# A change to a kernel

A Trainium2 kernel in raw Bass. Each change is traced through the code before it is run; then its result is given, and at the end why.

## The inputs

From the reference program:

~~~python
kernel_name = 'mk_gnn_preln_d2_gnn_r32_b66fb5'
~~~

The reference program's inputs, by name, type and shape:

~~~text
x: float32 [625, 256]
src: int32 [10625]
dst: int32 [10625]
edge_weight: float32 [10625]
L0_gnn_W0: float32 [512, 256]
L0_gnn_b0: float32 [256]
L0_gnn_W1: float32 [512, 256]
L0_gnn_b1: float32 [256]
L0_gnn_W2: float32 [512, 256]
L0_gnn_b2: float32 [256]
L0_gnn_Wf: float32 [1024, 256]
L0_gnn_bf: float32 [256]
L1_gnn_W: float32 [256, 256]
L1_gnn_bias: float32 [256]
L1_gnn_gamma: float32 [256]
L1_gnn_beta: float32 [256]
~~~

## The kernel

This version passes the check below. Parts that the changes do not touch are left out, as marked.

~~~python
from contextlib import ExitStack
import itertools
import math
import concourse.bass as bass
from concourse import mybir
F32 = mybir.dt.float32
F32R = mybir.dt.float32r
BF16 = mybir.dt.bfloat16
F16 = mybir.dt.float16
I32 = mybir.dt.int32
U8 = mybir.dt.uint8
ALU = mybir.AluOpType
ACT = mybir.ActivationFunctionType
AX = mybir.AxisListType
P = 128
NODES = 625
EDGES = 10625
D = 256
KF = D // P
LAYERS = 3
NB = 5
BLK = NODES // NB
EP = 125
TILES = EDGES // EP
PER = TILES // NB
NODES_E = NODES + 1
HALVES = ((0, 312), (312, NODES_E))
KINDS = 4
WINDOW = 28
MARGIN = 10
RING = 36
PAIRS = (PER + 1) // 2
OH = (NB - 1) * BLK + P
# ... lines 34 to 44 stand in the diff
    c, j = divmod(t, PER)
# ... lines 46 to 52 stand in the diff
def window_pieces(r):
    out = []
    for t in range(TILES):
        base = window_base(t)
        first, end = window_range(t)
        lo, hi = max(first, BLK * r), min(end, BLK * (r + 1))
        if lo < hi:
            out.append((t, lo - base, lo - BLK * r, hi - lo))
# ... lines 61 to 63 left out
class Steps:
    def __init__(self, eng, sem):
        self.eng, self.sem, self.n = eng, sem, 0
    def add(self, ins):
        self.n += 1
        ins.then_inc(self.sem, 1)
        return self.n
    def wait(self, n=None):
        self.eng.wait_ge(self.sem, self.n if n is None else n)
class Groups:
    def __init__(self, filled, banks):
        self.filled, self.banks = filled, banks
        self.index, self.bank, self.read, self.earlier = {}, {}, {}, {}
        self.last = {b: None for b in range(len(banks))}
        self.turn = 0
    def plan(self, names, read, first, banks=None):
        for i, name in enumerate(names):
            b = banks[i] if banks and banks[i] is not None else self.spare[self.turn % len(self.spare)]
            self.turn += not banks or banks[i] is None
            self.index[name] = len(self.index)
            self.bank[name], self.read[name] = self.banks[b], (read, first + i)
            self.earlier[name], self.last[b] = self.last[b], name
    def wait_free(self, eng, name):
        if self.earlier[name] is not None:
            eng.wait_ge(*self.read[self.earlier[name]])
    def wait_filled(self, eng, name):
        eng.wait_ge(self.filled, self.index[name] + 1)
def gnn_kernel(nc, x, src, dst, edge_weight, W0, b0, W1, b1, W2, b2, Wf, bf, W4, b4, gamma, beta, out):
    with ExitStack() as ctx:
        def psum(name, shape, dt):
            return ctx.enter_context(nc.psum_tensor(name, shape, dt))
        def sem(name):
            return ctx.enter_context(nc.semaphore(name))
        arena_base = (nc.sbuf_base + 31) // 32 * 32
        arena_top = [0]
        def size(shape, dt):
# ... lines 100 to 103 left out
        def sb(name, shape, dt):
            t = nc.alloc_sbuf_tensor_at(name, shape, dt, offset=arena_base + arena_top[0])
            arena_top[0] += size(shape, dt)
            return t
# ... lines 108 to 116 left out
        degree_f = sb("degree_f", [P, P], F32)
        node_id = sb("node_id", [EP, OH], F16)
        zeros_bf = sb("zeros_bf", [EP, P], BF16)
        ident_bf = sb("ident_bf", [TILES, TILES], BF16)
        pair_id = sb("pair_id", [EP, WINDOW, 2], F16)
        base_id = sb("base_id", [EP, NB, 18], F32)
        flag = sb("flag", [1, 1], I32)
        eps = sb("eps", [P, 1], F32)
        root_table = sb("root_table", [1, 1], F32)
        edge_rows_i = sb("edge_rows_i", [TILES, 2, EP], I32)
        edge_rows = sb("edge_rows", [TILES, 2, EP], F32)
        weight_rows = sb("weight_rows", [TILES, EP], F32)
# ... lines 129 to 135 stand in the diff
        dev = sb("dev", [EP, NB, PER], F32)
        dev_max = sb("dev_max", [EP, 1], F32)
        worst = sb("worst", [1, 1], F32)
        distance = sb("distance", [EP, IDS], F16)
        counts = sb("counts", [P, NB, NODES_E], F32R)
        parts = sb("parts", [BLK, NB, NB, KINDS - 1, BLK], F32)
        x_in = sb("x_in", [BLK, NB, D], F32)
        bf_all = sb("bf_all", [P, D], F32)
# ... lines 144 to 150 left out
        h0_t = sb("h0_t", [P, KF, NODES_E], F32)
        u_hi = sb("u_hi", [BLK, NB, D], F32R)
        u_lo = sb("u_lo", [BLK, NB, D], F32R)
        own = sb("own", [P, KF, NODES_E], F32)
        RAW = 3
        raw = [sb(f"raw{i}", [P, 2 * KF, D], F32) for i in range(RAW)]
        wf0 = sb("wf0", [P, KF, D], F32)
        wd = [None] + [[sb(f"wd{l}_{s}", [P, KF, D], F32R) for s in ("hi", "lo")] for l in range(1, LAYERS)]
        wb = [None] + [[sb(f"wb{l}_{s}", [P, KF, D], F32R) for s in ("hi", "lo")] for l in range(1, LAYERS)]
# ... lines 160 to 168 left out
        src_hot = sb("src_hot", [EP, RING, OH], BF16)
        windows0 = arena_top[0]
        dst_hot = sb("dst_hot", [EP, NB, KINDS, PAIRS, WINDOW, 2], BF16)
# ... lines 172 to 187 left out
        bank = [psum(f"bank{i}", [P, 512], F32) for i in range(8)]
        built = [bank[i][:, :].rearrange("p (k n) -> p k n", k=KINDS) for i in range(NB)]
        edges_loaded = sem("edges_loaded")
        edge_weights_loaded = sem("edge_weights_loaded")
        vecs_loaded = sem("vecs_loaded")
        x_loaded = sem("x_loaded")
        bias_loaded = sem("bias_loaded")
        wf0_loaded = sem("wf0_loaded")
        raw_loaded = [sem(f"raw_loaded{i}") for i in range(RAW)]
        ident_ready = sem("ident_ready")
# ... lines 198 to 203 stand in the diff
        edge_cols_ready = sem("edge_cols_ready")
        row_parts_ready = sem("row_parts_ready")
        parts_ready = sem("parts_ready")
# ... lines 207 to 209 left out
        weighted_windows_ready = sem("weighted_windows_ready")
        dev_ready = sem("dev_ready")
        flag_ready = sem("flag_ready")
        src_hot_vector = sem("src_hot_vector")
# ... lines 214 to 231 left out
        h0_t_ready = sem("h0_t_ready")
# ... lines 233 to 235 left out
        w_lo_vector = sem("w_lo_vector")
        filled = sem("filled")
        h_hi_ready = sem("h_hi_ready")
        h_lo_ready = sem("h_lo_ready")
        u_hi_ready = sem("u_hi_ready")
        u_lo_ready = sem("u_lo_ready")
# ... lines 242 to 261 left out
        out_stored = sem("out_stored")
        QUADS = [(f, h) for h in range(2) for f in range(KF)]
        AGG = [(f, h) for f in range(KF) for h in range(2)]
# ... lines 265 to 270 stand in the diff
        Y_GROUPS = [[(0, b) for b in range(4)], [(0, 4)], [(1, 0), (1, 1)], [(1, 2), (1, 3), (1, 4)]]
        groups = Groups(filled, bank)
        groups.spare = (5, 6, 7)
        groups.plan(["edges"], edge_cols_ready, 1)
        groups.plan(["parts"], weight_parts_ready, 1)
# ... lines 276 to 282 stand in the diff
        groups.plan([("cnt", 1)], has_edge_ready, 2, banks=(7,))
        groups.plan([("z", 0, 0), ("z", 0, 1)], z_read, 1, banks=(0, 1))
        groups.plan([("cnt", 2)], has_edge_ready, 3, banks=(5,))
        groups.plan([("z", 0, 2), ("z", 0, 3)], z_read, 3, banks=(2, 3))
        groups.plan([("head", 0, b) for b in range(NB)], x1_added, 1, banks=(4, 6, 7, 0, 1))
        wt_reads = 1
        for l in range(1, LAYERS):
            groups.plan([("u", l, b) for b in range(NB)], u_lo_ready, NB * l + 1,
                        banks=(5, 2, 3, 4, 6) if l == 1 else (5, 6, 7, 4, 0))
            groups.plan([("own", l, q) for q in range(4)], own_masked, 4 * l + 1, banks=(7, 5, 4, 6))
            groups.plan([("wt", i) for i in WT_TURNS[l]], weights_t_lo, wt_reads, banks=(7, 5, 4, 6, 7))
# ... lines 294 to 299 left out
        rows = lambda w: w.rearrange("(c p) n -> p c n", p=P)
# ... lines 301 to 308 left out
        HI_WB1, HI_WD1, HI_WF1, HI_WB2, HI_WD2, HI_WF23, HI_W4 = range(1, 8)
        block = ctx.enter_context(nc.Block())
        @block.sync
        def _(sp):
            sp.dma_start(edge_rows_i[:, 0, :], src.rearrange("(t p) -> t p", p=EP)).then_inc(edges_loaded, 16)
            sp.dma_start(edge_rows_i[:, 1, :], dst.rearrange("(t p) -> t p", p=EP)).then_inc(edges_loaded, 16)
            sp.wait_ge(edges_loaded, 32)
            for i, (to, source, loaded, freed) in enumerate(raw_plan):
                if freed:
                    sp.wait_ge(*freed)
                sp.dma_start(to[:, 0:source.shape[1], :], source).then_inc(loaded, 16)
                if i == 0:
# ... lines 321 to 323 left out
                    sp.dma_start(bf_all[:, :], bf.rearrange("(a d) -> a d", a=1).broadcast_to([P, D])).then_inc(bias_loaded, 16)
# ... lines 325 to 332 left out
        def _(pool):
            step = Steps(pool, pool_steps)
            step.add(pool.memset(ident[:, :], 0.0))
            step.wait()
            pool.affine_select(out=ident[:, :], in_=ident[:, :], compare_op=ALU.not_equal, fill=1.0,
                               base=0, pattern=[[-1, P]], channel_multiplier=1).then_inc(ident_ready, 1)
            pool.iota(base_id[:, :, :].rearrange("p c (a b) -> p c a b", b=3),
                      [[BLK, NB], [22, 6], [7, 3]], base=-MARGIN, channel_multiplier=0,
                      allow_small_or_imprecise_dtypes=True).then_inc(constants_ready, 1)
            pool.wait_ge(ident_ready, 1)
            pool.tensor_copy(ident_bf[:, :], ident[0:TILES, 0:TILES]).then_inc(constants_ready, 1)
# ... lines 344 to 367 stand in the diff
            def sum_weights(r):
                pool.wait_ge(parts_copied, NB * (r + 1))
                part = parts[:, r, :, :, :]
                step.add(pool.tensor_tensor(part[:, :, 1, :], part[:, :, 1, :], part[:, :, 2, :], ALU.add))
                step.wait()
                pool.tensor_tensor(part[:, :, 0, :], part[:, :, 0, :], part[:, :, 1, :],
                                   ALU.add).then_inc(weights_summed, 1)
            def mask_own_0(h):
                a, e = HALVES[h]
                pool.wait_ge(has_edge_ready, 2 + h)
                for f in range(KF):
# ... lines 379 to 385 stand in the diff
            mask_own_0(0)
            pool.wait_ge(block_built, NB * NB)
            pool.memset(weights_hi[:, :, NODES:NODES_E].bitcast(F32), 0.0)
            pool.memset(weights_lo[:, :, NODES:NODES_E].bitcast(F32), 0.0).then_inc(weights_padded, 1)
            mask_own_0(1)
            pool.wait_ge(u_lo_ready, NB + 1)
            low_part(HI_WB2, wb[2][1][:, :, :], raw[2][:, KF:2 * KF, :], wb[2][0][:, :, :])
            low_part(HI_WD2, wd[2][1][:, :, :], raw[2][:, 0:KF, :], wd[2][0][:, :, :])
            sum_weights(2)
            low_part(HI_WF23, wf23_lo[:, :, :], raw[1][:, :, :], wf23_hi[:, :, :])
            pool.wait_ge(u_lo_ready, 2 * NB + 1)
            sum_weights(3)
            sum_weights(4)
            low_part(HI_W4, w4[1][:, :, :], raw[2][:, 0:KF, :], w4[0][:, :, :])
# ... lines 400 to 405 stand in the diff
            def moments_of(b):
                step.add(dve.bn_stats(stats[0:BLK, b, :], x_in[:, b, :]))
            def variances(blocks):
                for b in blocks:
                    step.wait(step.n - len(blocks) + 1 if b == blocks[0] else None)
                    last = dve.bn_aggr(moments[0:BLK, b, :], stats[0:BLK, b, :])
                last.then_inc(variance_ready, 1)
            def scale_shift(blocks, ready):
                stds[0] += 1
                dve.wait_ge(std_ready, stds[0])
                lo, hi = blocks[0], blocks[-1] + 1
                step.add(dve.reciprocal(rstd[0:BLK, lo:hi], rstd[0:BLK, lo:hi]))
                step.wait()
# ... lines 419 to 437 stand in the diff
            def plain_window(c):
                ids = pair_id[:, :, :].unsqueeze(1).to_broadcast([EP, PAIRS, WINDOW, 2])
                at = rel[:, c, :].rearrange("p (a b) -> p a b", b=2).unsqueeze(2).to_broadcast([EP, PAIRS, WINDOW, 2])
# ... lines 441 to 451 stand in the diff
                                      ALU.is_equal).then_inc(src_hot_vector, 1)
            def difference(l):
# ... lines 454 to 476 stand in the diff
                if t == VECS_AT:
                    groups.wait_filled(dve, "vecs")
                    dve.wait_ge(constants_ready, 4)
                    dve.tensor_copy(vecs[:, :], groups.bank["vecs"][:, 0:6 * KF]).then_inc(vecs_ready, 1)
                    dve.tensor_copy(degree_r[:, :], degree_f[:, :]).then_inc(degree_ready, 1)
                if t % PER == PER - 2 and t // PER + 1 < NB:
# ... lines 483 to 494 stand in the diff
                    dve.tensor_reduce(dev_max[:, :], dev[:, :, :].rearrange("p c j -> p (c j)"), AX.X, ALU.max,
                                      apply_absolute_value=True).then_inc(dev_ready, 1)
                if t == FLAG_AT:
                    groups.wait_filled(dve, "dev")
                    step.add(dve.tensor_reduce(worst[:, :], groups.bank["dev"][0:1, 0:EP], AX.X, ALU.max))
                    step.wait()
# ... lines 501 to 504 left out
            def low_part(n_hi, lo, source, hi):
                dve.wait_ge(w_hi, n_hi)
                dve.tensor_tensor(lo, source, hi.bitcast(F32), ALU.subtract).then_inc(w_lo_vector, 1)
# ... lines 508 to 519 left out
            def add_head(l, b):
                if l == LAYERS - 1 and b == 0:
                    dve.wait_ge(xb_ready, 1)
                groups.wait_filled(dve, ("head", l, b))
# ... lines 524 to 541 stand in the diff
                for r in range(NB):
                    with dve.Fori(0, TILES) as t:
                        dve.wait_ge(slow_slot_free, t + (TILES * r + 1))
                        dve.tensor_scalar(slow_src, node_id[:, 0:IDS], edge_cols[:, 0, bass.ds(t, 1)], None, ALU.is_equal)
                        ids = node_id[:, BLK * r:BLK * (r + 1)]
                        at = edge_cols[:, 1, bass.ds(t, 1)]
                        dve.tensor_scalar(slow_dst[:, 0, :], ids, at, None, ALU.is_equal)
                        for k in range(3):
                            ins = dve.tensor_scalar(slow_dst[:, k + 1, :], ids, at, parts_f[:, k, bass.ds(t, 1)],
                                                    ALU.is_equal, ALU.mult)
                        ins.then_inc(slow_slot_ready, 1)
                    for s in range(NB):
                        dve.wait_ge(slow_built, NB * r + s + 1)
                        at = slice(BLK * r, BLK * (r + 1))
                        dve.tensor_copy(counts[0:rows_of(s), s, at], built[s][0:rows_of(s), 0, 0:BLK]).then_inc(slow_counts, 1)
# ... lines 557 to 562 left out
                        dve.tensor_tensor(counts_lo[0:rows_of(s), s, at], built[s][0:rows_of(s), 0, 0:BLK],
                                          counts[0:rows_of(s), s, at].bitcast(F32), ALU.subtract).then_inc(slow_copied, 1)
                dve.memset(counts_lo[:, :, NODES:NODES_E].bitcast(F32), 0.0).then_inc(slow_copied, 1)
# ... lines 566 to 568 left out
                    dve.tensor_scalar(inv_count[:, cols], c, 1.0, None, ALU.max).then_inc(slow_bounded, 1)
                    dve.wait_ge(slow_bounded, i + 1)
                    dve.reciprocal(inv_count[:, cols], inv_count[:, cols]).then_inc(slow_rows, 1)
                dve.wait_ge(slow_rows, 2)
# ... lines 573 to 578 stand in the diff
                if len(pairs) == 1:
                    return b[0:BLK, 0:BLK], t[:, r, BLK * s:BLK * (s + 1)]
                if pairs[1][0] == r:
                    return b[0:BLK, 0:4 * BLK], t[:, r, BLK * s:BLK * (s + 4)]
                return b[0:BLK, 0:4 * BLK].rearrange("p (r n) -> p r n", r=4), t[:, r:r + 4, BLK * s:BLK * (s + 1)]
            def z_step(l, q):
# ... lines 585 to 590 left out
                dve.tensor_tensor(pre_t[:, f, a:e], groups.bank[("z", l, q)][:, 0:e - a], inv_count[:, a:e],
                                  ALU.mult).then_inc(z_read, 1)
                dve.wait_ge(z_read, n)
                dve.wait_ge(own_masked, n)
                dve.tensor_tensor(pre_t[:, f, a:e], pre_t[:, f, a:e], own[:, f, a:e], ALU.add).then_inc(z_ready, 1)
            def h_low(l, q):
# ... lines 597 to 599 left out
                dve.scalar_tensor_tensor(out=h_lo[l + 1][:, f, a:e], in0=pre_t[:, f, a:e], scalar=0.0,
                                         in1=h_hi[l + 1][:, f, a:e].bitcast(F32), op0=ALU.max,
                                         op1=ALU.subtract).then_inc(h_lo_ready, 1)
            turned_count = [0]
            def turned_low(i):
# ... lines 605 to 607 left out
                dve.tensor_tensor(lo, p, turned(i, weights_hi)[1].bitcast(F32), ALU.subtract).then_inc(weights_t_lo, 1)
            def own_term(l, q):
# ... lines 610 to 614 left out
                dve.scalar_tensor_tensor(out=own[:, f, a:e], in0=groups.bank[("own", l, q)][:, 0:e - a],
                                         scalar=vecs[:, KF * l + f:KF * l + f + 1], in1=has_edge[:, a:e],
                                         op0=ALU.add, op1=ALU.mult).then_inc(own_masked, 1)
            for l in range(LAYERS):
# ... lines 619 to 625 left out
                if l == LAYERS - 1:
                    dve.wait_ge(bias_loaded, 16)
                    dve.wait_ge(x1_added, NB * l)
                    dve.tensor_tensor(x_in[:, :, :], x_in[:, :, :],
                                      bf_all[0:BLK, :].unsqueeze(1).to_broadcast([BLK, NB, D]),
                                      ALU.add).then_inc(xb_ready, 1)
# ... lines 632 to 645 left out
            def h4_low(b):
                step.add(dve.tensor_scalar(h4_rows[:, b, :], x_in[:, b, :], rstd[0:BLK, b:b + 1],
                                           shift[0:BLK, b:b + 1], ALU.mult, ALU.add))
                step.wait()
                dve.wait_ge(h4_hi_ready, b + 1)
                dve.scalar_tensor_tensor(out=u_lo[:, b, :], in0=h4_rows[:, b, :], scalar=0.0,
                                         in1=u_hi[:, b, :].bitcast(F32), op0=ALU.max,
                                         op1=ALU.subtract).then_inc(h4_lo_ready, 1)
            def s_low(q):
# ... lines 655 to 657 left out
                dve.tensor_tensor(s_lo[:, f, a:e], groups.bank[("s", q)][:, 0:e - a], s_hi[:, f, a:e].bitcast(F32),
                                  ALU.subtract).then_inc(s_lo_ready, 1)
# ... lines 660 to 662 left out
            first, second, third = LN_PARTS
# ... lines 664 to 690 left out
            for f in range(KF):
# ... lines 692 to 695 left out
                step.wait()
# ... lines 697 to 701 left out
                step.wait()
                step.add(dve.tensor_tensor(shift[:, f:f + 1], vec(3, f), shift[:, f:f + 1], ALU.subtract))
                step.wait()
# ... lines 705 to 707 left out
                step.wait()
                dve.scalar_tensor_tensor(out=shift[:, f:f + 1], in0=shift[:, f:f + 1], scalar=rstd[:, f:f + 1],
                                         in1=vec(5, f), op0=ALU.mult, op1=ALU.add)
                dve.tensor_tensor(scale[:, f:f + 1], rstd[:, f:f + 1], vec(4, f), ALU.mult).then_inc(bn_ready, 1)
            for i, pairs in enumerate(Y_GROUPS):
# ... lines 713 to 716 left out
                dve.tensor_tensor(o, o, groups.bank[("y", i)][0:BLK, 0:P * n].rearrange("p (b d) -> p b d", b=n),
                                  ALU.add).then_inc(out_ready, 1)
        @block.scalar
        def _(act):
            act.dma_start(weight_rows[:, :], edge_weight.rearrange("(t p) -> t p", p=EP)).then_inc(edge_weights_loaded, 16)
            x_rows = x.rearrange("(b p) d -> p b d", p=BLK)
            act.dma_start(x_in[0:FULL, :, :], x_rows[0:FULL]).then_inc(x_loaded, 16)
            act.dma_start(x_in[FULL:BLK, :, :], x_rows[FULL:BLK]).then_inc(x_loaded, 16)
            copy = lambda o, i: nc.scalar.activation(o, i, ACT.Copy)
# ... lines 726 to 731 stand in the diff
                nc.scalar.activation(o, variance, ACT.Sqrt, bias=eps[0:o.shape[0], :]).then_inc(std_ready, 1)
            def high_part(o, i):
                copy(o, i).then_inc(w_hi, 1)
            tiles_made = [0]
            def source_tile(t):
                if tiles_made[0]:
                    act.wait_ge(src_hot_scalar, tiles_made[0])
                tiles_made[0] += 1
                nc.scalar.activation(distance[:, :], node_id[:, 0:IDS], ACT.Abs, bias=edge_cols[:, 0, t:t + 1],
                                     scale=-1.0).then_inc(distance_ready, 1)
# ... lines 742 to 750 stand in the diff
                    a, e = HALVES[h]
                    groups.wait_filled(act, ("own", l, q))
# ... lines 753 to 759 stand in the diff
                groups.wait_filled(act, ("h0", b))
                t2 = groups.bank[("h0", b)][:, 0:KF * BLK].rearrange("p (f n) -> p f n", f=KF)
                copy(h0_t[:, :, BLK * b:BLK * (b + 1)], t2).then_inc(h0_t_ready, 1)
            root(rstd[0:BLK, 0:NB], moments[0:BLK, 0:NB, 1])
            for t in SCALAR_EARLY[3:]:
# ... lines 765 to 773 left out
            def copy_block(r, s):
                g = NB * r + s
                act.wait_ge(block_built, g + 1)
                n = rows_of(s)
                copy(counts[0:n, s, BLK * r:BLK * (r + 1)], built[s][0:n, 0, 0:BLK]).then_inc(counts_copied, 1)
                copy(parts[:, r, s, :, :], built[s][0:BLK, 1:KINDS, 0:BLK]).then_inc(parts_copied, 1)
# ... lines 780 to 804 stand in the diff
                r, s = pairs[0]
                if len(pairs) == 1:
                    return b[0:BLK, 0:BLK], weights_hi[:, r, BLK * s:BLK * (s + 1)]
# ... lines 808 to 811 left out
            def turned_high(i):
                groups.wait_filled(act, ("wt", i))
                p, hi = turned(i)
                copy(hi, p).then_inc(weights_t_hi, 1)
            for l in range(LAYERS):
# ... lines 817 to 827 left out
                if l == 0:
                    act.wait_ge(raw_loaded[1], 32)
                    high_part(wf23_hi[:, :, :], raw[1][:, :, :])
                if l == 1:
                    act.wait_ge(raw_loaded[2], 32)
# ... lines 833 to 837 left out
            def s_high(q):
# ... lines 839 to 841 left out
                copy(s_hi[:, f, a:e], groups.bank[("s", q)][:, 0:e - a]).then_inc(s_hi_ready, 1)
            def root4(n):
                part = LN_PARTS[n]
# ... lines 845 to 873 left out
        def _(pe):
# ... lines 875 to 879 left out
            def fill(name):
                groups.wait_free(pe, name)
                return groups.bank[name]
            def keep_warm(n):
                for _ in range(n):
                    pe.matmul(bank[4][:, :], zeros_bf[:, :], node_id[:, 0:512], start=True, stop=True)
            pe.wait_ge(ident_ready, 1)
            pe.wait_ge(edge_rows_ready, 1)
            o = fill("edges")
            for v in range(2):
                ins = pe.transpose(o[0:EP, TILES * v:TILES * (v + 1)], edge_rows[:, v, :], ident[0:TILES, 0:TILES])
            ins.then_inc(filled, 1)
            pe.wait_ge(row_parts_ready, 1)
            pe.wait_ge(constants_ready, 2)
            o = fill("parts")
            for v in range(3):
# ... lines 896 to 902 stand in the diff
                pe.transpose(fill("dev")[0:1, 0:EP], dev_max[:, :], ident[0:EP, 0:EP]).then_inc(filled, 1)
            def turn_h0(b):
                pe.wait_ge(h0_ready, b + 1)
                o = fill(("h0", b))
                for f in range(KF):
                    ins = pe.transpose(o[:, BLK * f:BLK * (f + 1)], h0[:, b, P * f:P * (f + 1)], ident[0:BLK, 0:BLK])
                ins.then_inc(filled, 1)
            def project(name, lhs, rhs, opens=True, closes=True):
                o = fill(name) if opens else groups.bank[name]
                for k in range(len(lhs)):
                    ins = three(o[0:BLK, 0:D], lhs[k], rhs[k], opens and k == 0, closes and k == len(lhs) - 1)
                if closes:
                    ins.then_inc(filled, 1)
            def feature_rows(hi, lo, b):
# ... lines 917 to 928 stand in the diff
                for q, (f, h) in enumerate(QUADS):
                    a, e = HALVES[h]
                    o = fill(("own", 0, q))[:, 0:e - a]
                    for k in range(KF):
                        ins = pe.matmul(o, raw[0][:, k, P * f:P * (f + 1)], h0_t[:, k, a:e],
                                        start=(k == 0), stop=(k == KF - 1))
                    ins.then_inc(filled, 1)
            def head_0():
                pe.wait_ge(wf0_loaded, 16)
                for b in range(NB):
                    o = fill(("head", 0, b))[0:BLK, 0:D]
                    for k in range(KF):
                        ins = pe.matmul(o, h0_t[:, k, BLK * b:BLK * (b + 1)], wf0[:, k, :],
                                        start=(k == 0), stop=(k == KF - 1))
                    ins.then_inc(filled, 1)
# ... lines 944 to 949 left out
            def own_terms(l):
                for q, (f, h) in enumerate(QUADS):
                    a, e = HALVES[h]
                    o = fill(("own", l, q))
                    fc = slice(P * f, P * (f + 1))
                    for k in range(KF):
                        ins = three(o[:, 0:e - a], (wd[l][0][:, k, fc], wd[l][1][:, k, fc]),
                                    (h_hi[l][:, k, a:e], h_lo[l][:, k, a:e]), k == 0, k == KF - 1)
                    ins.then_inc(filled, 1)
# ... lines 959 to 966 left out
            def turn_vecs():
                pe.wait_ge(vecs_loaded, 16 * 6)
                pe.transpose(fill("vecs")[:, 0:6 * KF], vec_rows[:, :], ident[0:6 * KF, 0:6 * KF]).then_inc(filled, 1)
# ... lines 970 to 976 left out
            def wait_tile(t):
# ... lines 978 to 980 left out
                else:
                    pe.wait_ge(src_hot_vector, made[0])
                if t % PER == 0:
                    pe.wait_ge(weighted_windows_ready, t // PER + 1)
            seen = 0
            for r in range(NB):
# ... lines 987 to 989 left out
                def place(s, i):
# ... lines 991 to 995 left out
                if r == 0:
                    for i in range(len(pieces)):
# ... lines 998 to 1003 left out
                        for s in range(NB):
                            ins = place(s, i)
                            if i == len(pieces) - 1:
                                ins.then_inc(block_built, 1)
                else:
                    for chunk in chunks:
                        for s in range(NB):
                            if chunk[0] == 0:
                                pe.wait_ge(parts_copied, NB * (r - 1) + s + 1)
                            if r == NB - 1 and s == NB - 1:
                                sum_counts(1, fill(("cnt", 1))).then_inc(filled, 1)
                            for i in range(*chunk):
# ... lines 1016 to 1018 left out
                                ins = place(s, i)
                            if chunk[1] == len(pieces):
                                ins.then_inc(block_built, 1)
# ... lines 1022 to 1027 left out
                if r == 2:
                    pe.wait_ge(degree_ready, 1)
                    sum_counts(0, fill(("cnt", 0))).then_inc(filled, 1)
# ... lines 1031 to 1033 left out
            with pe.If(general > 0):
                pe.wait_ge(parts_copied, NB * NB)
                pe.matmul(bank[0][:, 0:P], zeros_bf[:, :], zeros_bf[:, :], start=True, stop=True).then_inc(slow_slot_free, 1)
                for r in range(NB):
# ... lines 1038 to 1042 left out
                    with pe.Fori(0, TILES) as t:
                        pe.wait_ge(slow_slot_ready, t + (TILES * r + 1))
                        for s in range(NB):
                            ins = pe.matmul(built[s][:, :, 0:BLK], src_hot[:, 0, BLK * s:BLK * s + P], slow_dst,
                                            start=False, stop=False, skip_group_check=True)
                        ins.then_inc(slow_slot_free, 1)
# ... lines 1049 to 1063 left out
            def low_sums(l, h):
                a, e = HALVES[h]
                pe.wait_ge(u_lo_ready, NB * (l + 1))
# ... lines 1067 to 1071 left out
            def close_sums(l, h):
                a, e = HALVES[h]
                for k in range(NB):
                    if h == 0:
                        pe.wait_ge(u_lo_ready, NB * l + k + 1)
                    for f in range(KF):
                        for u in (u_hi, u_lo)[(k == 0):]:
                            ins = pe.matmul(bank[KF * h + f][:, 0:e - a], u[:, k, P * f:P * (f + 1)], counts[0:BLK, k, a:e],
                                            start=False, stop=(k == NB - 1 and u is u_lo), skip_group_check=True)
                        if k == NB - 1:
                            ins.then_inc(filled, 1)
            def sums_0():
                pe.wait_ge(u_lo_ready, 1)
# ... lines 1085 to 1098 left out
            def sums(l):
                pe.wait_ge(u_lo_ready, NB * l + 1)
# ... lines 1101 to 1107 left out
            def turn_weights(indices):
                for i in indices:
                    pe.wait_ge(weights_summed, max(SUM_ORDER.index(r) for r, s in TURNS[i]) + 1)
                    o = fill(("wt", i))
                    for n, (r, s) in enumerate(TURNS[i]):
                        ins = pe.transpose(o[0:BLK, BLK * n:BLK * (n + 1)], parts[:, r, s, 0, :], ident[0:BLK, 0:BLK])
                    ins.then_inc(filled, 1)
# ... lines 1115 to 1128 left out
            for b in range(NB):
                pe.wait_ge(h4_lo_ready, b + 1)
                for q, (f, h) in enumerate(QUADS):
# ... lines 1132 to 1134 left out
                    ins = three(o[:, 0:e - a], (u_hi[:, b, fc], u_lo[:, b, fc]),
# ... lines 1136 to 1139 left out
            for q, (f, h) in enumerate(AGG):
# ... lines 1141 to 1145 left out
                for k in range(KF):
                    ins = three(o[:, 0:e - a], (w4[0][:, k, fc], w4[1][:, k, fc]),
                                (s_hi[:, k, a:e], s_lo[:, k, a:e]), k == 0, k == KF - 1)
                ins.then_inc(filled, 1)
            for i, pairs in enumerate(Y_GROUPS):
                o = fill(("y", i))
                for n, (f, b) in enumerate(pairs):
                    pe.wait_ge(y_ready, 2 * f + (1 if b < 2 else 2))
                    ins = pe.transpose(o[0:BLK, P * n:P * (n + 1)], pre_t[:, f, BLK * b:BLK * (b + 1)], ident[:, :])
# ... lines 1155 to 1170 left out
~~~

## The check

Each version is built for the chip and then run in the instruction-level simulator with its race detector on. The run must end, and the outputs must be finite and agree with the reference within bounds. A version can fail by a data race, a semaphore race, a deadlock, NaN or inf, wrong values, a read of memory that it has not written, or a refusal by the build. The simulator fills memory that was never written with NaN and refuses most reads of bytes that still belong to an earlier tile. The race detector takes semaphore waits and drains, with what follows from them, as order. Queue order serves between TensorE's matmuls and transposes, except in the row-tile case below; on another engine it does not order a compute instruction's write after an earlier compute instruction's read, whatever the distance. It also counts as data races, when nothing orders them, two engines on one PSUM bank and 32-partition quadrant, reads included; two matmuls from different row tiles of one tiling mode into one bank and quadrant; and two Pool instructions in which different Q7 cores both read or both write the same 16 partitions, the cores being counted from each operand's start partition. A wait on an engine's compute instruction covers its earlier compute instructions. Most reads of SBUF or PSUM bytes last written under another tensor's name are refused, padding included.

## Change 1, to the kernel above

~~~diff
--- before.py
+++ after.py
@@ -34,11 +34,10 @@
 IDS, DEGREE = 626, 126
 EPS = 1e-5
 FULL = 112
-SCALAR_EARLY, SCALAR_LATER = (0, 4, 9, 13), {0: (38,), 1: (57,), 2: (76,)}
+SCALAR_EARLY, SCALAR_LATER = (0, 4, 9), {0: (36, 40), 1: (55,), 2: (72, 76)}
 SCALAR_TILES = SCALAR_EARLY + sum(SCALAR_LATER.values(), ())
-STATS_AT, SHIFT_AT, VECS_AT = 8, 11, 19
-U_AT = (23, 25, 28, 31, 33)
-DIFF_AT = (36, 45, 62)
+STATS_AT, SHIFT_AT, VECS_AT, DIFF_AT = (1, 2, 3, 5, 6), 8, 19, 37
+U_AT = (27, 32, 35)
 DEV_AT, FLAG_AT = 40, 74
 assert EP * TILES == EDGES and PER * NB == TILES and BLK * NB == NODES
 def window_base(t):
@@ -46,7 +45,7 @@
     return BLK * c + 22 * (j // 3) + 7 * (j % 3) - MARGIN
 def half_width(t):
     p = (t + 0.5) / TILES
-    return min(WINDOW // 2, round(5 + 18 * math.sqrt(p * (1 - p))))
+    return min(WINDOW // 2, 2 * round(2.5 + 9 * math.sqrt(p * (1 - p))))
 def window_range(t):
     middle = window_base(t) + WINDOW // 2
     return middle - half_width(t), middle + half_width(t)
@@ -129,7 +128,7 @@
         row_rest = sb("row_rest", [TILES, 2, EP], F32)
         row_parts = sb("row_parts", [TILES, 3, EP], BF16)
         edge_cols = sb("edge_cols", [EP, 2, TILES], F32)
-        weight_parts = sb("weight_parts", [EP, 3, NB, 2 * PAIRS], BF16)
+        weight_parts = sb("weight_parts", [EP, NB, 3, 2 * PAIRS], BF16)
         parts_f = sb("parts_f", [EP, 3, TILES], F32)
         rel = sb("rel", [EP, NB, 2 * PAIRS], F16)
         window_scale = sb("window_scale", [EP, NB, PER], F32)
@@ -198,6 +197,9 @@
         degree_ready = sem("degree_ready")
         constants_ready = sem("constants_ready")
         pool_steps = sem("pool_steps")
+        padding_ready = sem("padding_ready")
+        row_high_ready = sem("row_high_ready")
+        row_rest_ready = sem("row_rest_ready")
         weights_padded = sem("weights_padded")
         vector_steps = sem("vector_steps")
         edge_rows_ready = sem("edge_rows_ready")
@@ -265,6 +267,7 @@
         TURNS = [[(r, s) for s in range(4)] for r in range(NB)] + [[(r, 4) for r in range(4)], [(4, 4)]]
         COUNT_COLS = ((0, 2 * BLK), (2 * BLK, 4 * BLK), (4 * BLK, NODES_E))
         EARLY_SUMS = (0, 1)
+        U0_BLOCKS = ((0, 1), (2, 3), (4,))
         SUM_ORDER = (0, 1, 2, 3, 4)
         WT_TURNS = ((), (0, 1), (2, 4, 6, 3, 5))
         LN_PARTS = ((0, 1), (2, 3), (4,))
@@ -276,7 +279,8 @@
         groups.plan([("h0", b) for b in range(2)], h0_t_ready, 1)
         groups.plan(["vecs"], vecs_ready, 1)
         groups.plan([("h0", b) for b in range(2, NB)], h0_t_ready, 3)
-        groups.plan([("u", 0, b) for b in range(NB)], u_lo_ready, 1)
+        for blocks in U0_BLOCKS:
+            groups.plan([("u", 0, blocks[0])], u_lo_ready, blocks[-1] + 1)
         groups.plan([("own", 0, q) for q in range(4)], own_ready, 1)
         groups.plan(["dev"], flag_ready, 1)
         groups.plan([("cnt", 0)], has_edge_ready, 1, banks=(6,))
@@ -344,24 +348,11 @@
             step.add(pool.iota(node_id[:, :], [[1, OH]], base=0, channel_multiplier=0,
                                allow_small_or_imprecise_dtypes=True))
             step.wait()
-            pool.tensor_copy(pair_id[:, :, :], node_id[:, 0:WINDOW].unsqueeze(2).to_broadcast([EP, WINDOW, 2]))
-            pool.memset(rel[:, :, PER:2 * PAIRS], -2.0 * WINDOW)
-            pool.memset(weight_parts[:, :, :, PER:2 * PAIRS], 0.0)
-            pool.memset(eps[:, :], EPS)
-            step.add(pool.memset(degree_f[:, :], 0.0))
-            pool.memset(zeros_bf[:, :], 0.0).then_inc(constants_ready, 1)
-            pool.memset(src_hot[:, :, IDS:IDS + 1], 1.0)
-            pool.memset(src_hot[:, :, IDS + 1:OH], 0.0)
-            step.wait()
+            pool.tensor_copy(pair_id[:, :, :],
+                             node_id[:, 0:WINDOW].unsqueeze(2).to_broadcast([EP, WINDOW, 2])).then_inc(constants_ready, 1)
+            pool.wait_ge(padding_ready, 1)
             pool.affine_select(out=degree_f[:, :], in_=degree_f[:, :], compare_op=ALU.not_equal, fill=1.0,
-                               base=-DEGREE, pattern=[[0, P]], channel_multiplier=1)
-            pool.memset(counts[:, :, NODES:NODES_E].bitcast(F32), 0.0)
-            pool.memset(h0_t[:, :, NODES:NODES_E], 0.0).then_inc(constants_ready, 1)
-            scales = window_scale[:, :, :].rearrange("p c j -> p (c j)")
-            for half, run in itertools.groupby(range(TILES), half_width):
-                run = list(run)
-                last = pool.memset(scales[:, run[0]:run[-1] + 1], 1.0 / half)
-            last.then_inc(constants_ready, 1)
+                               base=-DEGREE, pattern=[[0, P]], channel_multiplier=1).then_inc(constants_ready, 1)
             def low_part(n_hi, lo, source, hi):
                 pool.wait_ge(w_hi, n_hi)
                 pool.tensor_tensor(lo, source, hi.bitcast(F32), ALU.subtract).then_inc(w_lo_pool, 1)
@@ -379,7 +370,7 @@
                     pool.wait_ge(own_ready, KF * h + f + 1)
                     pool.tensor_tensor(own[:, f, a:e], own[:, f, a:e], has_edge[:, a:e],
                                        ALU.mult).then_inc(own_masked, 1)
-            pool.wait_ge(src_hot_vector, TILES - len(SCALAR_TILES))
+            pool.wait_ge(w_lo_vector, 1)
             for r in EARLY_SUMS:
                 sum_weights(r)
             low_part(HI_WF1, wf1[1][:, :, :], raw[0][:, 0:KF, :], wf1[0][:, :, :])
@@ -400,6 +391,20 @@
         @block.vector
         def _(dve):
             step = Steps(dve, vector_steps)
+            dve.memset(zeros_bf[:, :], 0.0)
+            dve.memset(degree_f[:, :], 0.0)
+            dve.memset(src_hot[:, :, IDS:IDS + 1], 1.0)
+            dve.memset(src_hot[:, :, IDS + 1:OH], 0.0)
+            dve.memset(rel[:, :, PER:2 * PAIRS], -2.0 * WINDOW)
+            dve.memset(weight_parts[:, :, :, PER:2 * PAIRS], 0.0)
+            dve.memset(eps[:, :], EPS)
+            dve.memset(counts[:, :, NODES:NODES_E].bitcast(F32), 0.0)
+            dve.memset(h0_t[:, :, NODES:NODES_E], 0.0).then_inc(padding_ready, 1)
+            scales = window_scale[:, :, :].rearrange("p c j -> p (c j)")
+            for half, run in itertools.groupby(range(TILES), half_width):
+                run = list(run)
+                last = dve.memset(scales[:, run[0]:run[-1] + 1], 1.0 / half)
+            last.then_inc(padding_ready, 1)
             dve.wait_ge(edges_loaded, 32)
             dve.tensor_copy(edge_rows[:, 0:2, :], edge_rows_i[:, :, :]).then_inc(edge_rows_ready, 1)
             stds = [0]
@@ -419,19 +424,16 @@
                 dve.scalar_tensor_tensor(out=shift[0:BLK, lo:hi], in0=moments[0:BLK, lo:hi, 0], scalar=-1.0,
                                          in1=rstd[0:BLK, lo:hi], op0=ALU.mult, op1=ALU.mult).then_inc(ready, 1)
             dve.wait_ge(edge_weights_loaded, 16)
-            w = weight_rows[:, :]
-            for k in range(3):
-                last = dve.tensor_copy(row_parts[:, k, :], w)
-                if k < 2:
-                    step.add(last)
-                    step.wait()
-                    step.add(dve.tensor_tensor(row_rest[:, k, :], w, row_parts[:, k, :], ALU.subtract))
-                    step.wait()
-                    w = row_rest[:, k, :]
-            last.then_inc(row_parts_ready, 1)
+            for k in range(2):
+                dve.wait_ge(row_high_ready, k + 1)
+                if k:
+                    dve.wait_ge(row_rest_ready, k)
+                dve.tensor_tensor(row_rest[:, k, :], row_rest[:, k - 1, :] if k else weight_rows[:, :], row_parts[:, k, :],
+                                  ALU.subtract).then_inc(row_rest_ready, 1)
             groups.wait_filled(dve, "edges")
             e2 = groups.bank["edges"][0:EP, 0:2 * TILES].rearrange("p (v t) -> p v t", v=2)
             dve.wait_ge(constants_ready, 3)
+            dve.wait_ge(padding_ready, 2)
             dve.tensor_tensor(rel[:, :, 0:PER], e2[:, 1, :].rearrange("p (c j) -> p c j", c=NB),
                               base_id[:, :, 0:PER], ALU.subtract).then_inc(rel_ready, 1)
             dve.tensor_copy(edge_cols[:, :, :], e2).then_inc(edge_cols_ready, 1)
@@ -441,11 +443,10 @@
                 dve.tensor_tensor(dst_hot[:, c, 0], ids, at, ALU.is_equal).then_inc(window_ready, 1)
             def weighted_window(c):
                 dve.wait_ge(window_ready, c + 1)
-                for k in range(1, KINDS):
-                    part = weight_parts[:, k - 1, c, :].rearrange("p (a b) -> p a b", b=2)
-                    ins = dve.tensor_tensor(dst_hot[:, c, k], dst_hot[:, c, 0],
-                                            part.unsqueeze(2).to_broadcast([EP, PAIRS, WINDOW, 2]), ALU.mult)
-                ins.then_inc(weighted_windows_ready, 1)
+                shape = [EP, KINDS - 1, PAIRS, WINDOW, 2]
+                part = weight_parts[:, c].rearrange("p k (a b) -> p k a b", b=2).unsqueeze(3).to_broadcast(shape)
+                plain = dst_hot[:, c, 0].unsqueeze(1).to_broadcast(shape)
+                dve.tensor_tensor(dst_hot[:, c, 1:KINDS], plain, part, ALU.mult).then_inc(weighted_windows_ready, 1)
             def source_tile(t):
                 if t not in SCALAR_TILES:
                     dve.tensor_scalar(src_hot[:, t % RING, 0:IDS], node_id[:, 0:IDS], edge_cols[:, 0, t:t + 1], None,
@@ -454,23 +455,24 @@
                 r = raw[l]
                 dve.wait_ge(raw_loaded[l], 16)
                 dve.tensor_tensor(r[:, 0:KF, :], r[:, 0:KF, :], r[:, KF:2 * KF, :], ALU.subtract).then_inc(w_diff, 1)
-            def low_rows(name, b, n):
-                dve.wait_ge(u_hi_ready, n)
-                dve.tensor_tensor(u_lo[:, b, :], groups.bank[name][0:BLK, 0:D], u_hi[:, b, :].bitcast(F32),
-                                  ALU.subtract).then_inc(u_lo_ready, 1)
+            def low_rows(name, b, done, n=1):
+                dve.wait_ge(u_hi_ready, done)
+                rows = groups.bank[name][0:BLK, 0:n * D].rearrange("p (n d) -> p n d", n=n)
+                dve.tensor_tensor(u_lo[:, b:b + n, :], rows, u_hi[:, b:b + n, :].bitcast(F32),
+                                  ALU.subtract).then_inc(u_lo_ready, n)
             dve.wait_ge(rel_ready, 1)
             plain_window(0)
             groups.wait_filled(dve, "parts")
-            p3 = groups.bank["parts"][0:EP, 0:3 * TILES].rearrange("p (v c j) -> p v c j", v=3, c=NB)
+            p3 = groups.bank["parts"][0:EP, 0:3 * TILES].rearrange("p (v c j) -> p c v j", v=3, c=NB)
             dve.tensor_copy(weight_parts[:, :, :, 0:PER], p3).then_inc(weight_parts_ready, 1)
             dve.wait_ge(weight_parts_ready, 1)
             weighted_window(0)
             dve.wait_ge(edge_cols_ready, 1)
             for t in range(TILES):
-                if t == STATS_AT:
+                if t in STATS_AT:
                     dve.wait_ge(x_loaded, 32)
-                    for b in range(NB):
-                        moments_of(b)
+                    moments_of(STATS_AT.index(t))
+                if t == STATS_AT[-1] + 1:
                     variances(range(NB))
                 if t == SHIFT_AT:
                     scale_shift(range(NB), norm_ready)
@@ -483,12 +485,11 @@
                     plain_window(t // PER + 1)
                     weighted_window(t // PER + 1)
                 if t in U_AT:
-                    b = U_AT.index(t)
-                    low_rows(("u", 0, b), b, b + 1)
-                if t in DIFF_AT:
-                    difference(DIFF_AT.index(t))
+                    blocks = U0_BLOCKS[U_AT.index(t)]
+                    low_rows(("u", 0, blocks[0]), blocks[0], blocks[-1] + 1, len(blocks))
+                if t == DIFF_AT:
+                    difference(0)
                 if t == DEV_AT:
-                    dve.wait_ge(constants_ready, 5)
                     step.add(dve.scalar_tensor_tensor(out=dev[:, :, :], in0=rel[:, :, 0:PER], scalar=-(WINDOW - 1) / 2,
                                                       in1=window_scale[:, :, :], op0=ALU.add, op1=ALU.mult))
                     step.wait()
@@ -524,18 +525,19 @@
                 dve.wait_ge(x1_added, NB * (l - 1) + b + 1) if l else None
                 dve.tensor_tensor(x_in[:, b, :], x_in[:, b, :], groups.bank[("head", l, b)][0:BLK, 0:D],
                                   ALU.add).then_inc(x1_added, 1)
+            difference(1)
             low_part(HI_WB1, wb[1][1][:, :, :], raw[1][:, KF:2 * KF, :], wb[1][0][:, :, :])
-            low_part(HI_WD1, wd[1][1][:, :, :], raw[1][:, 0:KF, :], wd[1][0][:, :, :])
             dve.wait_ge(block_built, 3 * NB)
             dve.wait_ge(weighted_windows_ready, NB)
             inverse_rows(0)
+            low_part(HI_WD1, wd[1][1][:, :, :], raw[1][:, 0:KF, :], wd[1][0][:, :, :])
             inverse_rows(1)
             dve.wait_ge(flag_ready, 1)
             general = dve.value_load(flag[0:1, 0:1], min_val=0, max_val=1)
             with dve.If(general > 0):
                 dve.wait_ge(block_built, NB * NB)
                 dve.wait_ge(parts_copied, NB * NB)
-                dve.tensor_copy(parts_f[:, :, :].rearrange("p v (c j) -> p v c j", c=NB),
+                dve.tensor_copy(parts_f[:, :, :].rearrange("p v (c j) -> p c v j", c=NB),
                                 weight_parts[:, :, :, 0:PER]).then_inc(parts_ready, 1)
                 dve.wait_ge(parts_ready, 1)
                 dve.wait_ge(weights_summed, len(EARLY_SUMS))
@@ -573,6 +575,7 @@
             dve.wait_ge(block_built, NB * NB)
             edge_rows_of(0)
             edge_rows_of(1)
+            difference(2)
             def turned(i, t):
                 b, pairs = groups.bank[("wt", i)], TURNS[i]
                 r, s = pairs[0]
@@ -726,6 +729,12 @@
             stds = [0]
             act.wait_ge(ident_ready, 1)
             nc.scalar.activation(root_table[:, :], ident[0:1, 0:1], ACT.Sqrt)
+            act.wait_ge(edge_weights_loaded, 16)
+            copy(row_parts[:, 0, :], weight_rows[:, :]).then_inc(row_high_ready, 1)
+            for k in range(2):
+                act.wait_ge(row_rest_ready, k + 1)
+                last = copy(row_parts[:, k + 1, :], row_rest[:, k, :])
+                last.then_inc(row_high_ready if not k else row_parts_ready, 1)
             def root(o, variance):
                 stds[0] += 1
                 act.wait_ge(variance_ready, stds[0])
@@ -742,9 +751,10 @@
                 act.wait_ge(distance_ready, tiles_made[0])
                 nc.scalar.activation(src_hot[:, t % RING, 0:IDS], distance[:, :], ACT.Relu, bias=1.0,
                                      scale=-1.0).then_inc(src_hot_scalar, 1)
-            def high_rows(name, b):
+            def high_rows(name, b, n=1):
                 groups.wait_filled(act, name)
-                copy(u_hi[:, b, :], groups.bank[name][0:BLK, 0:D]).then_inc(u_hi_ready, 1)
+                rows = groups.bank[name][0:BLK, 0:n * D].rearrange("p (n d) -> p n d", n=n)
+                copy(u_hi[:, b:b + n, :], rows).then_inc(u_hi_ready, n)
             def own_terms(l, quads=range(4)):
                 for q in quads:
                     f, h = QUADS[q]
@@ -753,7 +763,8 @@
                     nc.scalar.activation(own[:, f, a:e], groups.bank[("own", l, q)][:, 0:e - a], ACT.Identity,
                                          bias=vecs[:, KF * l + f:KF * l + f + 1]).then_inc(own_ready, 1)
             act.wait_ge(edge_cols_ready, 1)
-            act.wait_ge(constants_ready, 4)
+            act.wait_ge(constants_ready, 3)
+            act.wait_ge(padding_ready, 1)
             for t in SCALAR_EARLY[:3]:
                 source_tile(t)
             def h0_high(b):
@@ -780,25 +791,28 @@
             for r in range(NB):
                 for s in range(NB):
                     copy_block(r, s)
-                    if r == 0:
-                        high_rows(("u", 0, s), s)
-                    if r == 1 and s:
-                        if s == 1:
+                    if r == 0 and s in (1, 3, 4):
+                        blocks = U0_BLOCKS[s // 2]
+                        high_rows(("u", 0, blocks[0]), blocks[0], len(blocks))
+                    if r == 1 and s >= NB - 2:
+                        if s == NB - 2:
                             act.wait_ge(vecs_ready, 1)
-                        own_terms(0, (s - 1,))
+                        own_terms(0, (0,) if s == NB - 2 else (1, 2, 3))
                 for t in SCALAR_LATER.get(r, ()):
                     if t >= RING:
                         act.wait_ge(block_built, NB * (last_block(t - RING) + 1))
                     source_tile(t)
                 if r == 2:
+                    act.wait_ge(raw_loaded[1], 16)
+                    high_part(wb[1][0][:, :, :], raw[1][:, KF:2 * KF, :])
+                if r == 3:
                     act.wait_ge(w_diff, 2)
-                    high_part(wb[1][0][:, :, :], raw[1][:, KF:2 * KF, :])
                     high_part(wd[1][0][:, :, :], raw[1][:, 0:KF, :])
-                if r == 3:
                     act.wait_ge(raw_loaded[0], 32)
                     high_part(wf1[0][:, :, :], raw[0][:, 0:KF, :])
+            act.wait_ge(raw_loaded[2], 16)
+            high_part(wb[2][0][:, :, :], raw[2][:, KF:2 * KF, :])
             act.wait_ge(w_diff, 3)
-            high_part(wb[2][0][:, :, :], raw[2][:, KF:2 * KF, :])
             high_part(wd[2][0][:, :, :], raw[2][:, 0:KF, :])
             def turned(i):
                 b, pairs = groups.bank[("wt", i)], TURNS[i]
@@ -896,7 +910,8 @@
                 ins = pe.matmul(o[0:EP, TILES * v:TILES * (v + 1)], row_parts[:, v, :], ident_bf[:, :],
                                 start=True, stop=True)
             ins.then_inc(filled, 1)
-            pe.wait_ge(constants_ready, 4)
+            pe.wait_ge(constants_ready, 3)
+            pe.wait_ge(padding_ready, 1)
             keep_warm(4)
             def turn_dev():
                 pe.wait_ge(dev_ready, 1)
@@ -917,12 +932,13 @@
                 return [(hi[:, k, BLK * b:BLK * (b + 1)], lo[:, k, BLK * b:BLK * (b + 1)]) for k in range(KF)]
             def neighbour_terms_0():
                 pe.wait_ge(raw_loaded[0], 16)
-                for b in range(NB):
-                    pe.wait_ge(h0_t_ready, b + 1)
-                    o = fill(("u", 0, b))[0:BLK, 0:D]
-                    for k in range(KF):
-                        ins = pe.matmul(o, h0_t[:, k, BLK * b:BLK * (b + 1)], raw[0][:, KF + k, :],
-                                        start=(k == 0), stop=(k == KF - 1))
+                for blocks in U0_BLOCKS:
+                    o = fill(("u", 0, blocks[0]))
+                    for i, b in enumerate(blocks):
+                        pe.wait_ge(h0_t_ready, b + 1)
+                        for k in range(KF):
+                            ins = pe.matmul(o[0:BLK, D * i:D * (i + 1)], h0_t[:, k, BLK * b:BLK * (b + 1)],
+                                            raw[0][:, KF + k, :], start=(k == 0), stop=(k == KF - 1))
                     ins.then_inc(filled, 1)
             def own_terms_0():
                 pe.wait_ge(w_diff, 1)
~~~

### Trace

1. Hunks in order.
 - Constants: three early ACT tiles (0, 4, 9), later ones 36, 40, 55, 72, 76. STATS_AT is a tuple, U_AT has three entries, DIFF_AT is 37.
 - `half_width` becomes even.
 - `weight_parts` becomes [EP, NB, 3, 18].
 - New semaphores `padding_ready`, `row_high_ready`, `row_rest_ready`.
 - `U0_BLOCKS`, and three "u" groups in place of five.
 - Pool: padding memsets removed, `constants_ready` renumbered, a `src_hot_vector` wait replaced by `w_lo_vector`.
 - DVE: takes the memsets; row parts are split with ACT; one weighted-window op; `low_rows` takes n blocks; differences 1 and 2 move.
 - ACT: row copies, `high_rows` of n blocks, own terms regrouped, high parts and their waits moved.
 - PE: new waits, two u blocks per bank.

2. `constants_ready` is now raised by Pool at base_id (1), ident_bf (2), pair_id (3) and degree_f (4). DVE waits for 3 before `rel`; ACT and PE wait for 3. The node_id iota precedes pair_id with `step.wait()`, so 3 covers it. VECS_AT waits for 4, the degree_f select. The old wait for 5 is gone with its use. Every printed wait is reachable.

3. Who now orders the padding? The ninth DVE memset raises `padding_ready` to 1, and the last scale memset raises it to 2. PE (`pe.wait_ge(padding_ready, 1)`) covers zeros_bf, src_hot columns 626 and 627, the counts pad and the h0_t pad. ACT's wait for 1 covers eps before `root`. Pool waits for 1 before selecting in place on degree_f. DVE waits for 2 before rel and weight_parts, which covers window_scale as well. A wait on a compute instruction covers the engine's earlier compute instructions, so no pad is read unordered. The src_hot memsets touch only columns from 626; the tiles write 0:626.

4. Row parts by hand. ACT copies part 0 after edge_weights_loaded 16: row_high 1. DVE waits for 1 and writes rest 0 = weight_rows − part 0: row_rest 1. ACT waits for 1 and copies part 1: row_high 2. DVE waits for row_high 2 and row_rest 1 and writes rest 1: row_rest 2. ACT waits for 2 and copies part 2: row_parts_ready 1. PE's wait for that covers the earlier ACT copies. No cycle, since ACT's part 0 needs only ident_ready and the DMA.

5. Weighted window: is the one big tensor_tensor legal? The Trainium skill's Vector state page names its layout as three 3-D patterns. Output `dst_hot[:, c, 1:KINDS]` has strides 504, 56, 2, 1 over 3, 9, 28, 2, contiguous, one run of 1512. `plain` is step 0 × 3 and a run of 504. `part` has k step 18 × 3, a step 2 × 9, 0 × 28, 1 × 2. Since 18 = 9·2, k and a merge to step 2 × 27, so three free dims remain. The old [EP,3,NB,18] layout would not have merged; the new one does. As written each pattern has four free dims, so legality rests on merging by the builder, which is not printed.

6. The copy into weight_parts: "p (v c j) -> p c v j" gives [125,5,3,17], steps 17, 85, 1, matching the output. The slow path's parts_f view has the same order. Both agree.

7. Bank plan. Spare order gives edges 5, parts 6, h0 7 and 5, vecs 6, h0 7, 5, 6, then u(0,0) 7, u(0,2) 5, u(0,4) 6, own 7, 5, 6, 7, dev 5. The u reads are freed at u_lo_ready 2, 4, 5, and `low_rows` adds 2, 2, 1. Own q3 waits for own_ready 1 from q0. Three "u" fills make three `filled` increments, so indices match.

8. Two u blocks per bank: 2·256 = 512 fp32 columns, exactly one bank. The second block's start=True clears bits over the whole bank. Does that hurt block one? Its two matmuls are already finished, and the skill's PSUM page says only bits, not data, are cleared. ACT waits for `filled`; DVE waits for `u_hi_ready` 2, 4, 5, so ACT and DVE never share the bank at once.

9. `then_inc(u_hi_ready, n)` with n = 2 on a compute instruction: the Trainium skill's overview says compute semaphores increment by 1. No printed compute instruction did otherwise before. Whether the builder enforces this is not shown; the waits themselves use totals 2, 4, 5 and hold.

10. Deadlock over own terms. ACT now reads own q0 after copy_block(1,3), which needs block_built 9, and q1..q3 after copy_block(1,4). PE's q3 fill waits for own_ready 1. The call site of `own_terms_0` is left out. Formerly q3 also needed own_ready 1, after copy_block(1,1) and block_built 7, which comes only in row 1's last chunk. A call after row 1 satisfies both. ACT's stall before copy_block(1,4) is later than the former stall, so row 2 is not held back more. A call inside row 1's last chunk remains a small unseen risk. DVE's u reads moved later (27, 32, 35), so they cannot outrun PE more than before.

11. Ring slots. Tiles 36 and 40 reuse slots 0 and 4; tiles 0 and 4 start at −10 and 19 and end in row 0. Tile 55 reuses 19 (base 129, row 1). Tiles 72 and 76 reuse 36 and 40 (bases 254, 284, row 2). Each is made after that row's copies and the block_built wait. PE first needs 36 and 40 in row 2, 55 in row 3, 72 and 76 in row 4. No cycle.

12. Statistics: moments at t = 1, 2, 3, 5, 6, variances at 7, shift at 8. No other `step.add` falls between, so `step.n - 5 + 1` names the first moment. ACT's root comes after tiles 0, 4, 9, which need nothing later from DVE.

13. Weights. ACT's order is wb1, wd1, wf1, wb2, wd2, matching 1 to 5. ACT takes wb1 at row 2 from raw[1][KF:], which difference(1) only reads. wd1 waits for w_diff 2, raised after the DVE loop; that loop needs at most tile 48's row 2, so block_built 15, already behind ACT. DVE's low WD1 waits for w_hi 2, which follows w_diff 2 through ACT and so orders the same-engine read. difference(2) needs block_built 25, and ACT waits for w_diff 3 only after all copies. Bodies of `inverse_rows` and `edge_rows_of` and the raw_plan are left out. Pool's `w_lo_vector` 1 follows the last DVE tile and needs only w_hi 1.

14. Even half widths stay at most 14, so base offsets stay non-negative; edges outside still raise the flag through the matching window_scale and take the slow path.

15. The printed orders close. The riskiest new access is the merged window multiply, closed by `weight_parts[:, c]` with k step 18 = 9·2. Remaining doubts are the increment of 2 and pattern merging, both of which would be build refusals, ahead of any deadlock at the unseen call site. A pass is expected.

Verdict before the run: it passes the check (chance of passing: 77 in 100).

### Result

The version passed the check. It also gave the right result on a Trainium2 chip.

## Why change 1 passed

A near version failed with a data race:

~~~text
PsumBankConflict: PSUM bank conflict (core 0): Activation READ(bank7) and the earlier PE WRITE(bank7) both use PSUM bank 7, partitions 0-31, and nothing orders them: the earlier instruction is PE instruction #119 and engine Activation is only synchronized with PE instructions through #117.
Prior Instruction I-1525 :  PE Matmult out=[dt.float32@bank7_set+256:[[512, 125], [1, 256]]] in=[dt.float32@raw0_89_set+768:[[1024, 128], [1, 256]], dt.float32@h0_t_85_set+751:[[1252, 128], [1, 125]]] start_tensor_calc=False stop_tensor_calc=True tile_size=(128, 128) tile_position=(0, 0)  update:S[filled]++1
[cut]
~~~

From that version to this one (the hunks that bear on the fault; 3 others are left out):

~~~diff
--- before.py
+++ after.py
@@ -76,15 +76,11 @@
         self.last = {b: None for b in range(len(banks))}
         self.turn = 0
-    def plan(self, names, read, first, banks=None, share=1):
+    def plan(self, names, read, first, banks=None):
         for i, name in enumerate(names):
-            place = i % share
-            if not place:
-                b = banks[i] if banks and banks[i] is not None else self.spare[self.turn % len(self.spare)]
-                self.turn += not banks or banks[i] is None
-                before = self.last[b]
+            b = banks[i] if banks and banks[i] is not None else self.spare[self.turn % len(self.spare)]
+            self.turn += not banks or banks[i] is None
             self.index[name] = len(self.index)
-            width = 512 // share
-            self.bank[name], self.read[name] = self.banks[b][:, width * place:width * (place + 1)], (read, first + i)
-            self.earlier[name], self.last[b] = before, name
+            self.bank[name], self.read[name] = self.banks[b], (read, first + i)
+            self.earlier[name], self.last[b] = self.last[b], name
     def wait_free(self, eng, name):
         if self.earlier[name] is not None:
@@ -272,4 +268,5 @@
         COUNT_COLS = ((0, 2 * BLK), (2 * BLK, 4 * BLK), (4 * BLK, NODES_E))
         EARLY_SUMS = (0, 1)
+        U0_BLOCKS = ((0, 1), (2, 3), (4,))
         SUM_ORDER = (0, 1, 2, 3, 4)
         WT_TURNS = ((), (0, 1), (2, 4, 6, 3, 5))
@@ -283,5 +280,6 @@
         groups.plan(["vecs"], vecs_ready, 1)
         groups.plan([("h0", b) for b in range(2, NB)], h0_t_ready, 3)
-        groups.plan([("u", 0, b) for b in range(NB)], u_lo_ready, 1, share=2)
+        for blocks in U0_BLOCKS:
+            groups.plan([("u", 0, blocks[0])], u_lo_ready, blocks[-1] + 1)
         groups.plan([("own", 0, q) for q in range(4)], own_ready, 1)
         groups.plan(["dev"], flag_ready, 1)
@@ -753,7 +752,8 @@
                 nc.scalar.activation(src_hot[:, t % RING, 0:IDS], distance[:, :], ACT.Relu, bias=1.0,
                                      scale=-1.0).then_inc(src_hot_scalar, 1)
-            def high_rows(name, b):
+            def high_rows(name, b, n=1):
                 groups.wait_filled(act, name)
-                copy(u_hi[:, b, :], groups.bank[name][0:BLK, 0:D]).then_inc(u_hi_ready, 1)
+                rows = groups.bank[name][0:BLK, 0:n * D].rearrange("p (n d) -> p n d", n=n)
+                copy(u_hi[:, b:b + n, :], rows).then_inc(u_hi_ready, n)
             def own_terms(l, quads=range(4)):
                 for q in quads:
@@ -792,6 +792,7 @@
                 for s in range(NB):
                     copy_block(r, s)
-                    if r == 0:
-                        high_rows(("u", 0, s), s)
+                    if r == 0 and s in (1, 3, 4):
+                        blocks = U0_BLOCKS[s // 2]
+                        high_rows(("u", 0, blocks[0]), blocks[0], len(blocks))
                     if r == 1 and s >= NB - 2:
                         if s == NB - 2:
@@ -932,10 +933,11 @@
             def neighbour_terms_0():
                 pe.wait_ge(raw_loaded[0], 16)
-                for b in range(NB):
-                    pe.wait_ge(h0_t_ready, b + 1)
-                    o = fill(("u", 0, b))[0:BLK, 0:D]
-                    for k in range(KF):
-                        ins = pe.matmul(o, h0_t[:, k, BLK * b:BLK * (b + 1)], raw[0][:, KF + k, :],
-                                        start=(k == 0), stop=(k == KF - 1))
+                for blocks in U0_BLOCKS:
+                    o = fill(("u", 0, blocks[0]))
+                    for i, b in enumerate(blocks):
+                        pe.wait_ge(h0_t_ready, b + 1)
+                        for k in range(KF):
+                            ins = pe.matmul(o[0:BLK, D * i:D * (i + 1)], h0_t[:, k, BLK * b:BLK * (b + 1)],
+                                            raw[0][:, KF + k, :], start=(k == 0), stop=(k == KF - 1))
                     ins.then_inc(filled, 1)
             def own_terms_0():
~~~

Bank sharing is where this change could most easily have broken. Blocks 0 and 1 now fill both halves of bank 7, and ACT and DVE read that bank. The rule comes from the stated check and the message: two engines on one bank and 32-partition quadrant need an order, reads included. The Trainium skill's PSUM page agrees that disjoint columns still collide.

The line that keeps it right is `ins.then_inc(filled, 1)`, placed after the inner `for i, b in enumerate(blocks)`. One group per pair means `groups.wait_filled(act, name)` is met only after the second block's last matmul.

The near version planned five groups with `share=2`: two names shared one bank, each with its own `filled` increment. Its second name took `before` as its earlier user, so PE did not wait for a read of the first half. The message's write, `bank7_set+256` from `h0_t_85_set+751`, is block 1 with k = 1. ACT was synchronized only through #117, likely block 0's last matmul, so its read, likely `high_rows` of block 0, was unordered with #119.

In the kernel before the change each "u" name had a bank to itself, and refilling waited for `u_lo_ready`.

The trace in hindsight. The forecast was right. Steps 7 and 8 decided it: bank 7 for the first pair, three `filled` increments for three fills, and ACT's wait on `filled`. Step 8 asked about cleared bits and about ACT against DVE; it did not spell out PE writing block 1 while ACT reads block 0, the near version's fault.

The pass settles the doubts of steps 5 and 9: the multiply as written was built, and an increment of 2 was accepted and gave right results, also on the chip. Step 10 rested on the unprinted call of `own_terms_0`, and step 13 left several bodies open; the run showed no deadlock or race there.

To carry over. When two results are packed into one PSUM bank and 32-partition quadrant, check that the semaphore releasing any reader on another engine is raised only after the last matmul into that bank, not after the reader's own half, unless PE waits for that read before it writes the other half.
